# A change to a kernel

A Trainium2 kernel in raw Bass. Each change is traced through the code before it is run; then its result is given, and at the end why.

## The inputs

From the reference program:

~~~python
kernel_name = 'mk_gnn_preln_d4_gnn_r64_4281f3'
~~~

The reference program's inputs, by name, type and shape:

~~~text
x: float32 [100000, 64]
src: int32 [50000]
dst: int32 [50000]
edge_attr_16: float32 [50000, 16]
edge_type_4: int32 [50000]
edge_weight1: float32 [50000, 1]
node_type_2: int32 [100000]
L0_gnn_w1_l: float32 [64, 128]
L0_gnn_w1_r: float32 [64, 128]
L0_gnn_w1_e: float32 [1, 128]
L0_gnn_att1: float32 [8, 16]
L0_gnn_b1: float32 [128]
L0_gnn_w2_l: float32 [128, 128]
L0_gnn_w2_r: float32 [128, 128]
L0_gnn_w2_e: float32 [1, 128]
L0_gnn_att2: float32 [2, 64]
L0_gnn_b2: float32 [64]
L0_gnn_wc: float32 [64, 64]
L0_gnn_bc: float32 [64]
L0_gnn_ln_g: float32 [64]
L0_gnn_ln_b: float32 [64]
L0_gnn_wr: float32 [64, 64]
L0_gnn_br: float32 [64]
L0_gnn_lnr_g: float32 [64]
L0_gnn_lnr_b: float32 [64]
L1_gnn_W: float32 [64, 64]
L1_gnn_a: float32 [1, 128]
L2_gnn_weight: float32 [8, 64, 64]
L2_gnn_w_comp: float32 [16, 8]
L2_gnn_bias: float32 [1, 64]
L3_gnn_W_l: float32 [64, 64]
L3_gnn_b_l: float32 [64]
L3_gnn_W_r: float32 [64, 64]
L3_gnn_b_r: float32 [64]
L3_gnn_W_e: float32 [16, 64]
L3_gnn_att: float32 [4, 16]
L3_gnn_bias: float32 [64]
L3_gnn_gamma: float32 [64]
L3_gnn_beta: float32 [64]
~~~

## The kernel

This version passes the check below. Parts that the changes do not touch are left out, as marked.

~~~python
from contextlib import ExitStack
import concourse.bass as bass
from concourse import mybir
ALU = mybir.AluOpType
ACT = mybir.ActivationFunctionType
F32 = mybir.dt.float32
I32 = mybir.dt.int32
BF16 = mybir.dt.bfloat16
X = mybir.AxisListType.X
P = 128
N, D = 100000, 64
E = 50000
CH = 512
J = CH // P
NCH = -(-E // CH)
EP = NCH * CH
EF = EP // P
U = 2
# ... lines 19 to 28 left out
class Chain:
    def __init__(self, eng, sem, per_step):
        self.eng, self.sem, self.per = eng, sem, per_step
    def at(self, it):
        self.base, self.n = it * self.per, 0
    def __call__(self, ins):
        self.n += 1
        ins.then_inc(self.sem, 1)
        self.eng.wait_ge(self.sem, self.base + self.n)
    def done(self):
        assert self.n == self.per, (self.n, self.per)
def steps(eng, body, last=NIT):
    body(0, True)
    with eng.Fori(1, last) as it:
        body(it, False)
def hold(eng, turn, *waits):
    for sem, value in waits:
        eng.wait_ge(sem, value)
        eng.sem_inc(turn, 1)
def rows(dram, n):
# ... lines 49 to 54 stand in the diff
    return dram[bass.ds(n * CH, CH)].unsqueeze(0).partition_broadcast(parts)
def flow(eng, stages, total=NCH, slots=2):
    stages = [(s[0], s[1], total if len(s) < 3 else s[2]) for s in stages]
    lag = max(s for s, _, _ in stages)
    first = -(-(lag + slots) // slots) * slots
    last = total // slots * slots
    def step(t):
        for s, fn, chunks in stages:
            n = t - s
            if 0 <= n < chunks:
                fn(n, n % slots, n // slots, n >= slots)
    for t in range(first):
        step(t)
    with eng.Fori(first // slots, last // slots) as i:
        for u in range(slots):
            for s, fn, _ in stages:
                n = i * slots + (u - s)
                fn(n, (u - s) % slots, i + (u - s) // slots, True)
    for t in range(last, total + lag):
        step(t)
def later(n, least=1):
    return not isinstance(n, int) or n >= least
def chunks_of(k, slots, total=NCH):
    return len(range(k, total, slots))
def bcast(ap, n):
    return ap.unsqueeze(2).to_broadcast([ap.shape[0], ap.shape[1], n])
class Mem:
# ... lines 82 to 89 left out
    def sb(self, name, shape, dt=F32):
        return self.ctx.enter_context(self.nc.sbuf_tensor(f"{self.tag}_{name}", shape, dt))
    def ps(self, name, shape, dt=F32):
        return self.ctx.enter_context(self.nc.psum_tensor(f"{self.tag}_{name}", shape, dt))
    def sem(self, name):
        self.semaphores.append(self.nc.alloc_semaphore(f"{self.tag}_{name}"))
        return self.semaphores[-1]
    def sems(self, name, n=U):
        return [self.sem(f"{name}{i}") for i in range(n)]
def setup_block(nc, a, T, C):
    with ExitStack() as ctx:
# ... lines 101 to 109 left out
        fn = m.sb("fn", [P, EF])
        st = m.sb("st", [P, EF])
# ... lines 112 to 181 left out
        def _(sp):
# ... lines 183 to 207 left out
            for dram, sbt in ((T["SRC"], srci), (T["DST"], dstg), (T["SCAT"], scat), (T["POS"], pos), (T["START"], st),
                              (T["KEEP"], keep), (T["ENDM"], en), (T["ET"], etf)):
                sp.dma_start(full(dram), sbt[:, :]).then_inc(stores, 16)
# ... lines 211 to 218 left out
            sp.dma_start(T["EA"][16:18, :].rearrange("a (b c) -> a b c", c=CH * 7),
                         ones[:, :].unsqueeze(1).to_broadcast([2, NCH // 7, CH * 7])).then_inc(stores, 16)
# ... lines 221 to 225 left out
            sp.dma_start(T["SSRC"][0:1].unsqueeze(0), minus[:, :]).then_inc(stores, 16)
# ... lines 227 to 229 left out
        def _(act):
            act.wait_ge(pads, 1)
            n = 0
            def load(dst, src):
                act.dma_start(dst, src).then_inc(wl, 16)
                return 1
# ... lines 236 to 251 left out
            for name, key in (("lng", "L0_gnn_ln_g"), ("lnb", "L0_gnn_ln_b"), ("lrg", "L0_gnn_lnr_g"), ("lrb", "L0_gnn_lnr_b"),
                              ("gamma", "L3_gnn_gamma"), ("beta", "L3_gnn_beta"), ("bias3", "L3_gnn_bias")):
                n += load(C[name][:, :], a[key].unsqueeze(0).partition_broadcast(P))
            n += load(C["bias2"][:, :], a["L2_gnn_bias"].partition_broadcast(P))
            for name, w, b in (("wca", "L0_gnn_wc", "L0_gnn_bc"), ("wra", "L0_gnn_wr", "L0_gnn_br")):
                n += load(C[name][0:D, :], a[w])
                n += load(C[name][D:D + 1, :], a[b].unsqueeze(0))
# ... lines 259 to 265 stand in the diff
                    n += load(C["cstk"][32 * r + 8 * q:32 * r + 8 * q + 8, 16 * q:16 * q + 16], comp)
            for name, key, H, W in (("att1b", "L0_gnn_att1", 8, 16), ("att2b", "L0_gnn_att2", 2, 64), ("att3b", "L3_gnn_att", 4, 16)):
                for h in range(H):
                    n += load(C[name][h * W:(h + 1) * W, h:h + 1], a[key][h].unsqueeze(1))
            act.wait_ge(wl, 16 * n)
PART_OPS = 5
def three_parts(nc, ch, x, parts, rest):
# ... lines 273 to 278 left out
def index_block(nc, a, T, C):
    with ExitStack() as ctx:
# ... lines 281 to 283 left out
        s_in, s_sc = m.sems("in"), m.sems("sc")
        lpt, ntt, tab = (m.sb(x, [P, NTAB], I32) for x in ("lpt", "ntt", "tab"))
        s_nt, s_tl, s_tc, s_tab, s_clr = (m.sem(x) for x in "nt tl tc tab clr".split())
        NTF = N // NTAB
        turn = m.sem("turn")
# ... lines 289 to 298 left out
        s_sort, s_seed, s_cl, s_ld, s_tq, s_tp, s_tr, sorted_, s_so = (
            m.sem(x) for x in "sort seed cl ld tq tp tr sorted so".split())
# ... lines 301 to 303 left out
        def _(sp):
            def positions(it, first):
                for k in range(U):
                    if not first:
                        sp.wait_ge(s_sc[k], 16 * J * it)
                    sp.dma_start(si[k][:, :], words(T["SCAT"], it * U + k)).then_inc(s_in[k], 16)
                    sp.dma_start(pv[k][:, :], words(T["POS"], it * U + k)).then_inc(s_in[k], 16)
            sp.wait_ge(s_clr, 1)
            sp.dma_start(ntt[0:NTF, :], a["node_type_2"][0:NTF * NTAB].rearrange("(p f) -> p f", f=NTAB)).then_inc(s_nt, 16)
            sp.dma_start(ntt[NTF:NTF + 1, 0:N - NTF * NTAB], a["node_type_2"][NTF * NTAB:N].unsqueeze(0)).then_inc(s_nt, 16)
# ... lines 314 to 405 left out
                        last = nc.tensor.transpose(bank[:, b * P:(b + 1) * P], tile_[:, b * P:(b + 1) * P], C["ident"][:, :])
                last.then_inc(s_tp, 1)
        @block.scalar
        def _(act):
            act.wait_ge(s_cl, 1)
            act.dma_start(srcs[0:full, :], a["src"][0:full * SF].rearrange("(p f) -> p f", f=SF)).then_inc(s_ld, 16)
            act.dma_start(srcs[full:full + 1, 0:E - full * SF], a["src"][full * SF:E].unsqueeze(0)).then_inc(s_ld, 16)
            for n, cur in enumerate(current_at_turns()):
                act.wait_ge(s_tp, n + 1)
                nc.scalar.activation(key[cur][:, :], bk[:, :], ACT.Copy)
                nc.scalar.activation(pay[cur][:, :], bp[:, :], ACT.Copy).then_inc(s_tr, 1)
def positions_block(nc, T):
    with ExitStack() as ctx:
        m = Mem(nc, ctx, "po")
        full = lambda t: t.rearrange("(p f) -> p f", f=EF)
# ... lines 421 to 427 stand in the diff
        def _(sp):
# ... lines 429 to 449 stand in the diff
def row_moments(nc, x, bn):
    for g in range(x.shape[1]):
        last = nc.vector.bn_stats(bn[:, g, :], x[:, g, :])
    return last
def norm_factors(nc, ch, bn, sm, ready):
    v = nc.vector
    me, ve, mo, vo = (bn[:, :, i] for i in (1, 2, 4, 5))
    mean2, t1, t2, var, y = (sm[:, i, :] for i in range(5))
    v.tensor_tensor(mean2, me, mo, ALU.add)
    v.tensor_tensor(t2, ve, vo, ALU.add)
    ch(v.tensor_tensor(t1, me, mo, ALU.subtract))
    ch(v.tensor_tensor(var, t1, t1, ALU.mult))
    ch(v.scalar_tensor_tensor(t1, var, 16.0, t2, ALU.mult, ALU.add))
    ch(v.tensor_scalar(var, t1, 1.0 / D, EPS, ALU.mult, ALU.add))
    ch(v.tensor_scalar(t1.bitcast(I32), var.bitcast(I32), 1, None, ALU.logical_shift_right))
    ch(v.tensor_scalar(y.bitcast(I32), t1.bitcast(I32), -1.0, RSQRT_SEED, ALU.mult, ALU.add))
    for _ in range(3):
        ch(v.tensor_tensor(t1, y, y, ALU.mult))
        ch(v.scalar_tensor_tensor(t2, t1, -0.5, var, ALU.mult, ALU.mult))
        ch(v.scalar_tensor_tensor(y, t2, 1.5, y, ALU.add, ALU.mult))
    v.scalar_tensor_tensor(sm[:, 5, :], mean2, -0.5, y, ALU.mult, ALU.mult).then_inc(ready, 1)
def gat_block(nc, a, T, C, tag, H, R, wide):
    with ExitStack() as ctx:
        m = Mem(nc, ctx, tag)
        W = P if wide else D
        SL = 4
        L = 2 if wide else 3
        slots = range(SL)
        NE = 18 if tag == "g" else 9
        ix = [m.sb(f"ix{k}", [P, 2, J], I32) for k in slots]
# ... lines 480 to 482 left out
        hT = [m.sb(f"hT{k}", [P, CH]) for k in slots]
# ... lines 484 to 497 left out
        if not wide:
            bn = m.sb("bn", [P, J * 2, 6])
            sm = m.sb("sm", [P, 6, J * 2])
            hn = [m.sb(f"hn{k}", [P, J, 2, D]) for k in slots]
# ... lines 502 to 504 left out
        if tag == "g":
            xb = [m.sb(f"xb{k}", [P, J, 2, D]) for k in slots]
        bT, bZ, bX, bS, bF0, bF1, bF2, bO = (m.ps(f"bank{b}", [P, CH]) for b in range(8))
        s_ix, s_g, s_xb, s_ext, s_start, s_st, s_xst = (m.sems(x, SL) for x in "ix g xb ext start st xst".split())
# ... lines 509 to 511 left out
        split = lambda t: t.rearrange("r (p j) -> r p j", j=J)
# ... lines 513 to 672 left out
        def _(act):
# ... lines 674 to 695 left out
            def features(n, k, q, old):
# ... lines 697 to 701 left out
                else:
                    f(xl[k][:, :], bZ[D:P, :] if tag == "g" else bX[:, :], ACT.Identity,
                      bias=C["bl3" if tag == "g" else "b1"][:, 0:1]).then_inc(S["xl"], 1)
# ... lines 705 to 738 left out
        def _(pe):
            mm, tr = nc.tensor.matmul, nc.tensor.transpose
            wz, we, att, sel = ((C["wz1"], C["we1p"], C["att1b"], C["sel8"]) if tag == "a" else
                                (None, C["we2p"], C["att2b"], C["sel2"]) if tag == "b" else
                                (C["wz3"], C["we3"], C["att3b"], C["sel4"]))
            def turn(n, k, q, old):
# ... lines 745 to 758 left out
                last.then_inc(S["hT"], 1)
# ... lines 760 to 779 left out
            def factors(n, k, q, old):
# ... lines 781 to 784 left out
                mm(bF1[0:R, :], sel[:, :], ex[k][:, 1, :], start=True, stop=True).then_inc(S["b"], 1)
# ... lines 786 to 798 left out
            flow(pe, stages, slots=SL)
def weights_block(nc, T, C):
    with ExitStack() as ctx:
        m = Mem(nc, ctx, "we")
        ab = m.sb("ab", [D, 2, P])
        pi = m.sb("pi", [P, 1], I32)
        p5 = m.sb("p5", [P, 1], I32)
# ... lines 806 to 812 stand in the diff
        s_ch, s_parts = m.sem("ch"), m.sem("parts")
        block = ctx.enter_context(nc.Block())
        @block.sync
        def _(sp):
            sp.wait_ge(s_ch, 1 + PART_OPS)
            for l, name in enumerate(("we1p", "we2p")):
                for row in range(9):
                    sp.dma_start(C[name][row:row + 1, :], parts[row // 3][0:1, l * P:(l + 1) * P]).then_inc(s_parts, 16)
# ... lines 821 to 825 left out
        def _(dve):
            v = nc.vector
            ch = Chain(dve, s_ch, 1 + PART_OPS)
            ch.at(0)
            v.tensor_copy(wrow[:, 0:P], C["we1"][:, :])
            ch(v.tensor_copy(wrow[:, P:2 * P], C["we2"][:, :]))
            three_parts(nc, ch, wrow, parts, rest)
            for q in range(2):
                last = v.tensor_copy(ab[:, q, :], C["a1"][:, q:q + 1].to_broadcast([D, P]))
            last.then_inc(s_ab, 1)
# ... lines 836 to 842 stand in the diff
            v.tensor_copy(C["w1t"][:, :], pt[:, :])
            v.tensor_copy(C["wft"][:, :, :], pf[:, :, :]).then_inc(s_end, 1)
        @block.tensor
        def _(pe):
            pe.wait_ge(s_ab, 1)
# ... lines 848 to 855 stand in the diff
        m = Mem(nc, ctx, "m")
        SL = 4
        four, two = range(SL), range(2)
        hr = [m.sb(f"hr{k}", [P, J, D]) for k in four]
        h = [m.sb(f"h{k}", [D + 1, CH]) for k in four]
        g1T = [m.sb(f"g1T{k}", [D + 1, CH]) for k in four]
        bn = m.sb("bn", [P, 2 * J, 6])
        sm = m.sb("sm", [P, 6, 2 * J])
        xn = [[m.sb(f"xn{l}{k}", [P, J, D]) for k in four] for l in two]
        xs = [[m.sb(f"xs{l}{k}", [P, J, D]) for k in four] for l in two]
# ... lines 866 to 870 left out
        s_hr, s_st = m.sems("hr", SL), m.sems("st", SL)
        s_th, s_h = m.sem("th"), m.sem("h")
        s_mm, s_xn, s_sc, s_g, s_bn = ([m.sem(f"{x}{l}") for l in two] for x in "mm xn sc g bn".split())
        s_t, s_gT, s_d1, s_one, s_pturn, s_f, s_chn = (m.sem(x) for x in "t gT d1 one pturn f chn".split())
        s_chs = [m.sem(f"chs{l}") for l in two]
# ... lines 876 to 878 left out
        def _(sp):
            def load(n, k, q, old):
                if old:
                    sp.wait_ge(s_th, n - SL + 1)
                sp.dma_start(hr[k][:, :, :], rows(T["HR"], n)).then_inc(s_hr[k], 16)
            flow(sp, [(0, load)], slots=SL)
        @block.tensor
        def _(pe):
# ... lines 887 to 892 left out
                    last = nc.tensor.transpose(ph[k % 2][:, j * P:(j + 1) * P], hr[k][:, j, :], C["ident"][:, :])
                last.then_inc(s_th, 1)
            def first(n, k, q, old):
                pe.wait_ge(s_h, n + 1)
# ... lines 897 to 902 left out
            def turn(n, k, q, old):
# ... lines 904 to 907 left out
                    last = nc.tensor.transpose(pt[k % 2][:, j * P:(j + 1) * P], g[0][k][:, j, :], C["ident"][:, :])
# ... lines 909 to 919 left out
        def _(dve):
# ... lines 921 to 929 left out
            def moments(l):
                def fn(n, k, q, old):
                    dve.wait_ge(s_mm[l], n + 1)
                    row_moments(nc, pa[l][k % 2], bn[:, l * J:(l + 1) * J, :]).then_inc(s_bn[l], 1)
                    dve.wait_ge(s_bn[l], n + 1)
# ... lines 935 to 944 left out
            def scale(l):
                gb, bb = (C[x][:, :].unsqueeze(1).to_broadcast([P, J, D]) for x in gain[l])
                def fn(n, k, q, old):
                    gains[l].at(n)
                    dve.wait_ge(s_xn[l], n + 1)
                    if old:
                        dve.wait_ge(s_g[l], n - SL + 1)
                    gains[l](v.tensor_tensor(xs[l][k][:, :, :], xn[l][k][:, :, :], gb, ALU.mult))
                    v.tensor_tensor(xs[l][k][:, :, :], xs[l][k][:, :, :], bb, ALU.add).then_inc(s_sc[l], 1)
                    gains[l].done()
# ... lines 955 to 971 left out
                def fn(n, k, q, old):
                    act.wait_ge(s_f, n + 1 + 3 * l)
                    if old:
                        act.wait_ge(s_sc[l], n - SL + 1)
                    for j in range(J):
                        last = f(xn[l][k][:, j, :], pa[l][k % 2][:, j, :], ACT.Identity,
                                 bias=sm[:, 5, l * J + j:l * J + j + 1], scale=sm[:, 4, l * J + j:l * J + j + 1])
                    last.then_inc(s_xn[l], 1)
                return fn
            def gelu(l):
                def fn(n, k, q, old):
                    act.wait_ge(s_sc[l], n + 1)
                    if old:
                        act.wait_ge(s_d1, n - SL + 1)
                    f(g[l][k][:, :, :], xs[l][k][:, :, :], ACT.Gelu).then_inc(s_g[l], 1)
# ... lines 987 to 1002 left out
        two = range(2)
        ix = [m.sb(f"ix{k}", [P, 2, J], I32) for k in two]
        dg = [m.sb(f"dg{k}", [P, J, 2, D]) for k in two]
        xb = [m.sb(f"xb{k}", [P, J, 2, D]) for k in two]
        xs = [m.sb(f"xs{k}", [P, J, 2, D]) for k in two]
        hn = [m.sb(f"hn{k}", [P, J, 2 * D]) for k in two]
# ... lines 1009 to 1011 left out
        bn = m.sb("bn", [P, J * 2, 6])
        sm = m.sb("sm", [P, 6, J * 2])
        s_ix, s_g, s_ld, s_dd, s_hs, s_es = (m.sems(x, 2) for x in "ix g ld dd hs es".split())
        s_xs, s_f, s_hn, s_e, s_ch, s_che, s_turn = (m.sem(x) for x in "xs f hn e ch che turn".split())
# ... lines 1016 to 1019 left out
            def load(n, k, q, old):
                if old:
                    sp.wait_ge(s_g[k], NG * q)
                sp.dma_start(ix[k][:, 0, :], words(T["PSRC"], n)).then_inc(s_ix[k], 16)
                sp.dma_start(ix[k][:, 1, :], words(T["PDST"], n)).then_inc(s_ix[k], 16)
                if old:
                    sp.wait_ge(s_xs, n - 1)
                sp.dma_start(xb[k][:, :, :, :], rows(T["XSD"], n).rearrange("p j (s d) -> p j s d", s=2)
                             ).then_inc(s_ld[k], 16)
# ... lines 1029 to 1095 left out
        SL = 4
        ix = [m.sb(f"ix{k}", [P, J], I32) for k in range(SL)]
        val = [m.sb(f"val{k}", [P, J]) for k in range(SL)]
        s_ix, s_g, s_st = (m.sems(x, SL) for x in "ix g st".split())
        s_turn = m.sem("turn")
# ... lines 1101 to 1104 left out
            def load(n, k, q, old):
                if old:
                    sp.wait_ge(s_g[k], 16 * J * q)
                sp.dma_start(ix[k][:, :], words(T["EID"], n)).then_inc(s_ix[k], 16)
                if not gather:
                    sp.dma_start(val[k][:, :], words(T["SA"], n)).then_inc(s_ix[k], 16)
# ... lines 1111 to 1147 left out
        s_ld, s_st, s_ch, s_pe, s_up, s_ex, s_exd = (m.sem(x) for x in "ld st ch pe up ex exd".split())
# ... lines 1149 to 1162 left out
                    last = nc.tensor.transpose(prow[:, q, :], col[:, q:q + 1], C["ident"][:, :])
# ... lines 1164 to 1166 left out
                nc.tensor.transpose(pcol[:, :], carry[:, lo:lo + P], C["ident"][0:1, 0:1]).then_inc(s_pe, 1)
# ... lines 1168 to 1180 left out
            ch(v.tensor_scalar(B["last"][:, :], B["nlast"][:, :], -1.0, BIG, ALU.add, ALU.mult))
# ... lines 1182 to 1211 left out
def mix_block(nc, T, C):
    with ExitStack() as ctx:
        m = Mem(nc, ctx, "e")
        SL = 4
        four = range(SL)
        hs = [m.sb(f"hs{k}", [P, J, D]) for k in four]
        al = [m.sb(f"al{k}", [P, J]) for k in four]
        kp = [m.sb(f"kp{k}", [D, CH]) for k in four]
        dd = [m.sb(f"dd{k}", [P, J, D]) for k in four]
        mg = [m.sb(f"mg{k}", [P, J, D]) for k in four]
        ag = [m.sb(f"ag{k}", [D, CH]) for k in four]
# ... lines 1223 to 1228 left out
        s_ld, s_st = m.sems("ld", SL), m.sems("st", SL)
        s_mg, s_t, s_ag, s_w, s_ng, s_ex, s_o, s_ch, s_clear, s_pturn = (
            m.sem(x) for x in "mg t ag w ng ex o ch clear pturn".split())
        block = ctx.enter_context(nc.Block())
        split = lambda t: t.rearrange("r (p j) -> r p j", j=J)
        @block.sync
        def _(sp):
            def load(n, k, q, old):
                if old:
                    sp.wait_ge(s_o, n - SL + 1)
                for dst, src in ((hs[k][:, :, :], rows(T["HS"], n)), (al[k][:, :], words(T["AL"], n)),
                                 (kp[k][:, :], line(T["KEEP"], n, D)), (dd[k][:, :, :], rows(T["D1D"], n))):
                    sp.dma_start(dst, src).then_inc(s_ld[k], 16)
            flow(sp, [(0, load)], slots=SL)
        @block.vector
        def _(dve):
# ... lines 1245 to 1255 left out
            def sums(n, k, q, old):
# ... lines 1257 to 1261 left out
                v.tensor_tensor_scan(ag[k][:, :], kp[k][:, :], pt[k % 2][:, :], ag[(k - 1) % SL][:, CH - 1:CH],
                                     ALU.mult, ALU.add).then_inc(s_ag, 1)
# ... lines 1264 to 1266 left out
            def result(n, k, q, old):
# ... lines 1268 to 1270 left out
                if old:
                    dve.wait_ge(s_st[k], 16 * q)
                v.scalar_tensor_tensor(o[k][:, :, :], t[k][:, :, :], -1.0, dd[k][:, :, :], ALU.add, ALU.add
                                       ).then_inc(s_o, 1)
# ... lines 1275 to 1277 left out
        def _(pe):
            def turn(n, k, q, old):
# ... lines 1280 to 1283 left out
                    last = nc.tensor.transpose(split(pt[k % 2][:, :])[:, :, j], mg[k][:, j, :], C["ident"][:, :])
                last.then_inc(s_t, 1)
            def project(n, k, q, old):
                pe.wait_ge(s_ag, n + 1)
                if old:
                    pe.wait_ge(s_o, n - SL + 1)
                for j in range(J):
                    last = nc.tensor.matmul(pw[k][:, j, :], split(ag[k][:, :])[:, :, j], C["w1t"][:, :],
                                            start=True, stop=True)
# ... lines 1293 to 1295 left out
        def _(act):
# ... lines 1297 to 1299 left out
            def store(n, k, q, old):
                act.wait_ge(s_o, n + 1)
                act.dma_start(rows(T["D2"], n), o[k][:, :, :]).then_inc(s_st[k], 16)
            flow(act, [(4, store), (3, exponents)], slots=SL)
            for k in four:
                act.wait_ge(s_st[k], 16 * chunks_of(k, SL))
            act.dma_start(T["D2"][SENT:SENT + 1, :], T["D1"][SENT:SENT + 1, :]).then_inc(s_st[0], 16)
            act.wait_ge(s_st[0], 16 * chunks_of(0, SL) + 16)
# ... lines 1308 to 1477 stand in the diff
        m = Mem(nc, ctx, "fs")
        s_a, s_d = m.sem("a"), m.sem("d")
        block = ctx.enter_context(nc.Block())
        @block.vector
        def _(dve):
            nc.vector.tensor_tensor(C["c3row"][:, :], C["c3row"][:, :], C["bias2"][0:1, :], ALU.add).then_inc(s_a, 1)
        @block.sync
        def _(sp):
            sp.wait_ge(s_a, 1)
            sp.dma_start(T["D3"][SENT:SENT + 1, :], C["c3row"][:, :]).then_inc(s_d, 16)
            sp.wait_ge(s_d, 16)
            sp.dma_start(C["c3"][:, :], T["D3"][SENT].unsqueeze(0).partition_broadcast(P)).then_inc(s_d, 16)
            sp.wait_ge(s_d, 32)
def batch_block(nc, T, C):
    F = 56
    NC = EF // F
    with ExitStack() as ctx:
        m = Mem(nc, ctx, "bn")
        em = m.sb("em", [P, EF])
        ag = [m.sb(f"ag{i}", [P, F, D]) for i in range(2)]
        q = [m.sb(f"q{i}", [P, F, D]) for i in range(2)]
        sq = [m.sb(f"sq{i}", [P, F, D]) for i in range(2)]
        part = m.sb("part", [P, 2, NC, D])
        tot = m.sb("tot", [P, 2, D])
        t = m.sb("t", [P, 6, D])
        ps = m.ps("ps", [P, 2 * D])
        s_em, s_q, s_sq, s_r, s_ch, s_pe = (m.sem(x) for x in "em q sq r ch pe".split())
        s_ld = m.sems("ld", 2)
# ... lines 1506 to 1508 left out
        def _(sp):
            sp.dma_start(em[:, :], T["ENDM"].rearrange("(p f) -> p f", f=EF)).then_inc(s_em, 16)
            for c in range(NC):
                if c >= 2:
                    sp.wait_ge(s_q, c - 1)
                sp.dma_start(ag[c % 2][:, :, :], ag_v[:, c * F:(c + 1) * F, :]).then_inc(s_ld[c % 2], 16)
# ... lines 1515 to 1561 left out
            ch(v.tensor_tensor(C["k1"][:, :], y, C["gamma"][:, :], ALU.mult))
            ch(v.tensor_tensor(t1, mean, C["bias3"][:, :], ALU.add))
            ch(v.tensor_tensor(t2, C["bias3"][:, :], t1, ALU.subtract))
            ch(v.tensor_tensor(t1, t2, C["k1"][:, :], ALU.mult))
            ch(v.tensor_tensor(C["k0"][:, :], t1, C["beta"][:, :], ALU.add))
def nodes_block(nc, a, out, C):
    G = 20
    NR = P * G
    NF = N // NR
    PT = (N - NF * NR) // G
    SL = 3
    assert NF % SL == 0 and (NF * P + PT) * G == N
    with ExitStack() as ctx:
        m = Mem(nc, ctx, "n")
        x, x3, h, t, gl, y = ([m.sb(f"{name}{k}", [P, G, D]) for k in range(SL)] for name in "x x3 h t gl y".split())
        bn = m.sb("bn", [P, G, 6])
        sm = m.sb("sm", [P, 6, G])
        s_ld, s_st = m.sems("ld", SL), m.sems("st", SL)
        s_x3, s_f, s_h, s_t, s_gl, s_y, s_ch = (m.sem(q) for q in "x3 f h t gl y ch".split())
        block = ctx.enter_context(nc.Block())
        parts = lambda n: PT if isinstance(n, int) and n == NF else P
# ... lines 1583 to 1589 left out
            def load(n, k, q, old):
                if old:
                    sp.wait_ge(s_x3, n - SL + 1)
                sp.dma_start(x[k][0:parts(n), :, :], rows_of(a["x"], n)).then_inc(s_ld[k], 16)
# ... lines 1594 to 1601 left out
                nc.gpsimd.tensor_tensor(x3[k][0:np_, :, :], x[k][0:np_, :, :], bc("c3", np_), ALU.add).then_inc(s_x3, 1)
# ... lines 1603 to 1621 left out
                v.tensor_tensor(t[k][0:np_, :, :], h[k][0:np_, :, :], bc("k0", np_), ALU.add).then_inc(s_t, 1)
# ... lines 1623 to 1630 left out
        def _(act):
            f = nc.scalar.activation
            def normed(n, k, q, old):
# ... lines 1634 to 1637 left out
                for g in range(G):
                    last = f(h[k][0:np_, g, :], x3[k][0:np_, g, :], ACT.Relu,
                             bias=sm[0:np_, 5, g:g + 1], scale=sm[0:np_, 4, g:g + 1])
# ... lines 1641 to 1647 left out
            def store(n, k, q, old):
# ... lines 1649 to 1654 left out
def targets_block(nc, T, out, C):
    with ExitStack() as ctx:
        m = Mem(nc, ctx, "o")
        SL = 4
        four = range(SL)
        ix = [m.sb(f"ix{k}", [P, J], I32) for k in four]
        ag, h, x3, t1, t2, t3, gl, y = ([m.sb(f"{n}{k}", [P, J, D]) for k in four] for n in
                                        "ag h x3 t1 t2 t3 gl y".split())
        s_ld, s_sc = m.sems("ld", SL), m.sems("sc", SL)
        s_t, s_gl, s_y, s_ch, s_turn, s_spturn = (m.sem(q) for q in "t gl y ch turn spturn".split())
        block = ctx.enter_context(nc.Block())
        @block.sync
        def _(sp):
            def load(n, k, q, old):
                if old:
                    hold(sp, s_spturn, (s_y, n - SL + 1), (s_sc[k], 16 * J * q))
                for dst, src in ((ix[k][:, :], words(T["SCAT"], n)), (ag[k][:, :, :], rows(T["AG"], n)),
                                 (h[k][:, :, :], rows(T["HN3"], n)), (x3[k][:, :, :], rows(T["X3"], n))):
                    sp.dma_start(dst, src).then_inc(s_ld[k], 16)
            flow(sp, [(0, load)], slots=SL)
        @block.vector
        def _(dve):
            v = nc.vector
            ch = Chain(dve, s_ch, 2)
            k1, k0 = (C[w][:, :].unsqueeze(1).to_broadcast([P, J, D]) for w in ("k1", "k0"))
# ... lines 1680 to 1686 left out
            def result(n, k, q, old):
# ... lines 1688 to 1693 left out
        def _(act):
            def gelu(n, k, q, old):
                act.wait_ge(s_t, n + 1)
# ... lines 1697 to 1699 left out
        def _(pool):
# ... lines 1701 to 1707 left out
            for k in four:
                pool.wait_ge(s_sc[k], 16 * J * chunks_of(k, SL))
# ... lines 1710 to 1715 left out
def program(nc, a, out):
    T = {}
    def table(name, shape, dt=F32):
        T[name] = nc.dram_tensor(f"t_{name}", shape, dt, kind="Internal").ap()
# ... lines 1720 to 1726 left out
    table("EA", [18, EP])
    table("XSD", [EP, 2 * D])
    table("SSRC", [SORTED + 2])
    table("EID", [SORTED], I32)
    table("EL", [SORTED])
    table("AL", [SORTED])
    table("H1", [EP, P])
# ... lines 1734 to 1740 stand in the diff
        C = {name: m.sb(name, shape) for name, shape in (
            ("ident", [P, P]), ("sel8", [8, P]), ("sel2", [2, P]), ("sel4", [4, D]), ("att1b", [P, 8]),
            ("att2b", [P, 2]), ("att3b", [D, 4]), ("ones_row", [1, P]), ("wz1", [P, P]), ("we1", [1, P]),
            ("wl2", [P, P]), ("wr2", [P, P]), ("we2", [1, P]), ("wz3", [P, P]), ("we3", [18, P]), ("b1", [P, 1]),
            ("b2", [D, 1]),
# ... lines 1746 to 1753 stand in the diff
        weights_block(nc, T, C)
        index_block(nc, a, T, C)
        gat_block(nc, a, T, C, "a", 8, P, False)
        positions_block(nc, T)
        gat_block(nc, a, T, C, "b", 2, P, True)
        mlp_block(nc, T, C)
# ... lines 1760 to 1787 left out
~~~

## The check

Each version is built for the chip and then run in the instruction-level simulator with its race detector on. The run must end, and the outputs must be finite and agree with the reference within bounds. A version can fail by a data race, a semaphore race, a deadlock, NaN or inf, wrong values, a read of memory that it has not written, or a refusal by the build. The simulator fills memory that was never written with NaN and refuses most reads of bytes that still belong to an earlier tile. The race detector takes semaphore waits and drains, with what follows from them, as order. Queue order serves between TensorE's matmuls and transposes, except in the row-tile case below; on another engine it does not order a compute instruction's write after an earlier compute instruction's read, whatever the distance. It also counts as data races, when nothing orders them, two engines on one PSUM bank and 32-partition quadrant, reads included; two matmuls from different row tiles of one tiling mode into one bank and quadrant; and two Pool instructions in which different Q7 cores both read or both write the same 16 partitions, the cores being counted from each operand's start partition. A wait on an engine's compute instruction covers its earlier compute instructions. Most reads of SBUF or PSUM bytes last written under another tensor's name are refused, padding included.

## Change 1, to the kernel above

~~~diff
--- before.py
+++ after.py
@@ -49,6 +49,12 @@
     return dram[bass.ds(n * CH, CH), :].rearrange("(p j) d -> p j d", j=J)
 def words(dram, n):
     return dram[bass.ds(n * CH, CH)].rearrange("(p j) -> p j", j=J)
+def rows_of_two(dram, n):
+    return dram[bass.ds(n * 2 * CH, 2 * CH), :].rearrange("(u p j) d -> p u j d", u=2, j=J)
+def words_of_two(dram, n):
+    return dram[bass.ds(n * 2 * CH, 2 * CH)].rearrange("(u p j) -> p u j", u=2, j=J)
+def line_of_two(dram, n, parts):
+    return dram[bass.ds(n * 2 * CH, 2 * CH)].unsqueeze(0).partition_broadcast(parts)
 def cols(dram, n):
     return dram[:, bass.ds(n * CH, CH)]
 def line(dram, n, parts):
@@ -259,7 +265,9 @@
             n += load(C["w1"][:, :], a["L1_gnn_W"])
             for q in range(2):
                 n += load(C["a1"][:, q:q + 1], a["L1_gnn_a"][0, q * D:(q + 1) * D].unsqueeze(1))
-            n += load(C["wflat"][:, :, :], a["L2_gnn_weight"].rearrange("b i o -> (b i o)").rearrange("(q p i) -> p q i", p=P, i=D))
+            for q in range(4):
+                n += load(C["wflat"][:, q % 2, q // 2, :],
+                          a["L2_gnn_weight"].rearrange("b i o -> (b i o)").rearrange("(q p i) -> q p i", p=P, i=D)[q])
             comp = a["w_comp_t"]
             for r in range(4):
                 for q in range(4):
@@ -421,7 +429,7 @@
         raw = [m.sb(f"raw{i}", [P, EF], I32) for i in range(2)]
         at = [m.sb(f"at{i}", [P, EF], I32) for i in range(2)]
         kind = [m.sb(f"kind{i}", [P, EF], I32) for i in range(2)]
-        et, part, rel = (m.sb(x, [P, EF]) for x in ("et", "part", "rel"))
+        et, ks, rel = (m.sb(x, [P, EF]) for x in ("et", "ks", "rel"))
         s_ld, s_ch, s_done, s_st = (m.sem(x) for x in "ld ch done st".split())
         block = ctx.enter_context(nc.Block())
         @block.sync
@@ -429,21 +437,21 @@
             for t, name in ((raw[0], "VSRC"), (raw[1], "VDST"), (et, "ET")):
                 sp.dma_start(t[:, :], full(T[name])).then_inc(s_ld, 16)
             sp.wait_ge(s_done, 1)
-            for t, name in ((at[0], "PSRC"), (at[1], "PDST"), (rel, "REL")):
+            for t, name in ((at[0], "PSRC"), (at[1], "PDST"), (rel, "REL"), (ks, "KS")):
                 sp.dma_start(full(T[name]), t[:, :]).then_inc(s_st, 16)
-            sp.wait_ge(s_st, 48)
+            sp.wait_ge(s_st, 64)
         @block.vector
         def _(dve):
             v = nc.vector
-            ch = Chain(dve, s_ch, 2)
+            ch = Chain(dve, s_ch, 1)
             ch.at(0)
             dve.wait_ge(s_ld, 48)
             for i in range(2):
                 v.tensor_scalar(at[i][:, :], raw[i][:, :], 1, None, ALU.logical_shift_right)
                 last = v.tensor_scalar(kind[i][:, :], raw[i][:, :], 1, None, ALU.bitwise_and)
             ch(last)
-            ch(v.scalar_tensor_tensor(part[:, :], kind[0][:, :], 8.0, et[:, :], ALU.mult, ALU.add))
-            v.scalar_tensor_tensor(rel[:, :], kind[1][:, :], 4.0, part[:, :], ALU.mult, ALU.add).then_inc(s_done, 1)
+            v.tensor_copy(ks[:, :], kind[0][:, :])
+            v.scalar_tensor_tensor(rel[:, :], kind[1][:, :], 4.0, et[:, :], ALU.mult, ALU.add).then_inc(s_done, 1)
             ch.done()
 LN_OPS = 15
 RSQRT_SEED = float(0x5F3759DF)
@@ -806,7 +814,7 @@
         s_ab, s_iota, s_p5, s_pe, s_end = (m.sem(x) for x in "ab iota p5 pe end".split())
         pw = m.ps("pw", [P, P])
         pt = m.ps("pt", [D, D])
-        pf = m.ps("pf", [D, 4, P])
+        pf = m.ps("pf", [P, 2, P])
         wrow = m.sb("wrow", [1, 2 * P])
         parts = [m.sb(f"part{i}", [1, 2 * P], BF16) for i in range(3)]
         rest = [m.sb(f"rest{i}", [1, 2 * P]) for i in range(2)]
@@ -836,7 +844,7 @@
             dve.wait_ge(s_iota, 1)
             v.tensor_scalar(p5[:, :], pi[:, :], 5, None, ALU.logical_shift_right).then_inc(s_p5, 1)
             dve.wait_ge(s_p5, 1)
-            for q in range(4):
+            for q in range(2):
                 v.tensor_scalar(C["relp"][:, q:q + 1], p5[:, :], float(4 * q), None, ALU.add)
             dve.wait_ge(s_pe, 1)
             v.tensor_copy(C["wb"][:, :], pw[:, :])
@@ -848,8 +856,8 @@
             for q in range(2):
                 nc.tensor.matmul(pw[:, q * D:(q + 1) * D], ab[:, q, :], C["w1"][:, :], start=True, stop=True)
             nc.tensor.transpose(pt[:, :], C["w1"][:, :], C["ident"][0:D, 0:D])
-            for q in range(4):
-                last = nc.tensor.transpose(pf[:, q, :], C["wflat"][:, q, :], C["ident"][:, :])
+            for q in range(2):
+                last = nc.tensor.transpose(pf[:, q, :], C["wflat"][:, q, :, :].rearrange("p c i -> p (c i)"), C["ident"][:, :])
             last.then_inc(s_pe, 1)
 def mlp_block(nc, T, C):
     with ExitStack() as ctx:
@@ -1308,170 +1316,198 @@
 def relation_block(nc, T, C):
     with ExitStack() as ctx:
         m = Mem(nc, ctx, "f")
-        two = range(2)
-        ix = [m.sb(f"ix{k}", [P, J], I32) for k in two]
-        dg = [m.sb(f"dg{k}", [P, J, D]) for k in two]
-        xb = [m.sb(f"xb{k}", [P, J, D]) for k in two]
-        xs = [m.sb(f"xs{k}", [P, J, D]) for k in two]
-        hn = [m.sb(f"hn{k}", [P, J, D]) for k in two]
-        hT = [m.sb(f"hT{k}", [D, CH]) for k in two]
-        rl = [m.sb(f"rl{k}", [P, CH]) for k in two]
-        kp = [m.sb(f"kp{k}", [D, CH]) for k in two]
-        d2 = [m.sb(f"d2{k}", [P, J, D]) for k in two]
-        d2b = [m.sb(f"d2b{k}", [P, J, D]) for k in two]
-        sel = [[m.sb(f"sel{k}{g}", [P, CH]) for g in range(4)] for k in two]
-        ag = [m.sb(f"ag{k}", [D, CH]) for k in two]
-        o = [m.sb(f"o{k}", [P, J, D]) for k in two]
+        SL = 4
+        NB = NCH // 2
+        G = 2 * J
+        four, two = range(SL), range(2)
+        ix = [m.sb(f"ix{k}", [P, 2, J], I32) for k in four]
+        dg = [m.sb(f"dg{k}", [P, 2, J, D]) for k in four]
+        xb = [m.sb(f"xb{k}", [P, 2, J, D]) for k in four]
+        ks = [m.sb(f"ks{k}", [P, 2, J]) for k in four]
+        xs = [m.sb(f"xs{k}", [P, 2, J, D]) for k in two]
+        hn = [m.sb(f"hn{k}", [P, 2, J, 2, D]) for k in two]
+        hT = [m.sb(f"hT{k}", [P, 2, CH]) for k in two]
+        rl = [m.sb(f"rl{k}", [P, 2, CH]) for k in two]
+        kp = [m.sb(f"kp{k}", [D, 2, CH]) for k in two]
+        d2 = [m.sb(f"d2{k}", [P, 2, J, D]) for k in two]
+        d2b = m.sb("d2b", [P, 2, J, D])
+        sel = [[[m.sb(f"sel{k}{u}{g}", [P, CH]) for g in two] for u in two] for k in two]
+        ag = [m.sb(f"ag{k}", [D, 2, CH]) for k in two]
+        o = [m.sb(f"o{k}", [P, 2, J, D]) for k in two]
         srow = m.sb("srow", [1, D])
-        bn = m.sb("bn", [P, J, 6])
-        sm = m.sb("sm", [P, 6, J])
-        b_turn = m.ps("turn", [P, CH])
-        b_v = [m.ps(f"v{g}", [P, CH]) for g in range(4)]
-        b_m = [m.ps(f"m{k}", [P, CH]) for k in two]
-        b_back = m.ps("back", [P, CH])
-        s_ix, s_g, s_xb, s_rl, s_kp, s_d2, s_st = (m.sems(x, 2) for x in "ix g xb rl kp d2 st".split())
-        s_xs, s_f, s_hn, s_t, s_h, s_v, s_sel, s_m, s_ag, s_b, s_o, s_ch, s_cho, s_turn, s_end, s_pturn = (
-            m.sem(x) for x in "xs f hn t h v sel m ag b o ch cho turn end pturn".split())
+        bn = m.sb("bn", [P, G, 6])
+        sm = m.sb("sm", [P, 6, G])
+        by_kind = m.sb("bykind", [P, 2, 2, G])
+        b_turn = [m.ps(f"turn{u}", [P, CH]) for u in two]
+        b_v = [m.ps(f"v{g}", [P, CH]) for g in two]
+        b_m = [m.ps(f"m{u}", [P, CH]) for u in two]
+        b_back = [m.ps(f"back{k}", [P, 2, J, D]) for k in two]
+        s_ix, s_g, s_xb = (m.sems(x, SL) for x in "ix g xb".split())
+        s_rl, s_kp, s_d2, s_st = (m.sems(x, 2) for x in "rl kp d2 st".split())
+        s_xs, s_n, s_f, s_hn, s_t, s_h, s_v, s_sel, s_m, s_ag, s_b, s_o, s_ch, s_cho, s_turn, s_end, s_pturn = (
+            m.sem(x) for x in "xs n f hn t h v sel m ag b o ch cho turn end pturn".split())
         block = ctx.enter_context(nc.Block())
         split = lambda t: t.rearrange("r (p j) -> r p j", j=J)
+        counted = lambda n, k, q: 2 * q + k // 2 + 1
         @block.sync
         def _(sp):
             def load(n, k, q, old):
                 if old:
-                    sp.wait_ge(s_g[k], 16 * J * q)
-                sp.dma_start(ix[k][:, :], words(T["PSRC"], n)).then_inc(s_ix[k], 16)
-                if old:
-                    sp.wait_ge(s_xs, n - 1)
-                sp.dma_start(xb[k][:, :, :], rows(T["XSD"], n)[:, :, 0:D]).then_inc(s_xb[k], 16)
+                    sp.wait_ge(s_g[k], 16 * G * q)
+                sp.dma_start(ix[k][:, :, :], words_of_two(T["PSRC"], n)).then_inc(s_ix[k], 16)
+                if old:
+                    sp.wait_ge(s_f, n - SL + 1)
+                for u in two:
+                    sp.dma_start(xb[k][:, u, :, :], rows_of_two(T["XSD"], n)[:, u, :, 0:D]).then_inc(s_xb[k], 16)
+                sp.dma_start(ks[k][:, :, :], words_of_two(T["KS"], n)).then_inc(s_xb[k], 16)
             def relations(n, k, q, old):
-                if old:
+                if later(n, 2):
                     sp.wait_ge(s_sel, 4 * (n - 1))
-                sp.dma_start(rl[k][:, :], line(T["REL"], n, P)).then_inc(s_rl[k], 16)
+                sp.dma_start(rl[k % 2][:, :, :].rearrange("p u c -> p (u c)"), line_of_two(T["REL"], n, P)).then_inc(s_rl[k % 2], 16)
             def keeps(n, k, q, old):
-                if old:
-                    sp.wait_ge(s_ag, n - 1)
-                sp.dma_start(kp[k][:, :], line(T["KEEP"], n, D)).then_inc(s_kp[k], 16)
+                if later(n, 2):
+                    sp.wait_ge(s_ag, 2 * (n - 1))
+                sp.dma_start(kp[k % 2][:, :, :].rearrange("p u c -> p (u c)"), line_of_two(T["KEEP"], n, D)).then_inc(s_kp[k % 2], 16)
             def before(n, k, q, old):
-                if old:
+                if later(n, 2):
                     sp.wait_ge(s_o, n - 1)
-                sp.dma_start(d2[k][:, :, :], rows(T["D2"], n)).then_inc(s_d2[k], 16)
-            flow(sp, [(0, load), (4, before), (3, keeps), (1, relations)])
+                sp.dma_start(d2[k % 2][:, :, :, :], rows_of_two(T["D2"], n)).then_inc(s_d2[k % 2], 16)
+            flow(sp, [(0, load), (3, before), (2, keeps), (1, relations)], total=NB, slots=SL)
         @block.gpsimd
         def _(pool):
             def gather(n, k, q, old):
                 hold(pool, s_turn, (s_ix[k], 16 * (q + 1)))
                 if old:
-                    hold(pool, s_turn, (s_xs, n - 1))
-                for j in range(J):
-                    nc.gpsimd.indirect_dma_start(
-                        dg[k][:, j, :], None, T["D2"],
-                        bass.IndirectOffsetOnAxis(ap=ix[k][:, j:j + 1], axis=0)).then_inc(s_g[k], 16)
-            flow(pool, [(0, gather)])
+                    hold(pool, s_turn, (s_xs, n - SL + 1))
+                for u in two:
+                    for j in range(J):
+                        nc.gpsimd.indirect_dma_start(
+                            dg[k][:, u, j, :], None, T["D2"],
+                            bass.IndirectOffsetOnAxis(ap=ix[k][:, u, j:j + 1], axis=0)).then_inc(s_g[k], 16)
+            flow(pool, [(0, gather)], total=NB, slots=SL)
         @block.vector
         def _(dve):
             v = nc.vector
             for k in two:
-                last = v.memset(ag[k][:, :], 0.0)
+                last = v.memset(ag[k][:, :, :], 0.0)
             last.then_inc(s_end, 1)
             dve.wait_ge(s_end, 1)
-            ch, cho = Chain(dve, s_ch, 1 + LN_OPS), Chain(dve, s_cho, 1)
-            b2 = C["bias2"][:, :].unsqueeze(1).to_broadcast([P, J, D])
+            ch, cho = Chain(dve, s_ch, 2 + LN_OPS), Chain(dve, s_cho, 1)
+            b2 = C["bias2"][:, :].unsqueeze(1).to_broadcast([P, G, D])
+            flat = lambda t: t.rearrange("p u j d -> p (u j) d")
             def norm(n, k, q, old):
                 ch.at(n)
-                dve.wait_ge(s_g[k], 16 * J * (q + 1))
-                dve.wait_ge(s_xb[k], 16 * (q + 1))
-                if old:
+                dve.wait_ge(s_g[k], 16 * G * (q + 1))
+                dve.wait_ge(s_xb[k], 48 * (q + 1))
+                if later(n, 2):
                     dve.wait_ge(s_hn, n - 1)
-                v.tensor_tensor(xs[k][:, :, :], dg[k][:, :, :], xb[k][:, :, :], ALU.add).then_inc(s_xs, 1)
+                v.tensor_tensor(xs[k % 2][:, :, :, :], dg[k][:, :, :, :], xb[k][:, :, :, :], ALU.add).then_inc(s_xs, 1)
                 dve.wait_ge(s_xs, n + 1)
-                ch(row_moments(nc, xs[k], bn))
+                ch(row_moments(nc, flat(xs[k % 2][:, :, :, :]), bn))
+                norm_factors(nc, ch, bn, sm, s_n)
+                dve.wait_ge(s_n, n + 1)
                 if later(n):
                     dve.wait_ge(s_hn, n)
-                norm_factors(nc, ch, bn, sm, s_f)
+                of_source = ks[k][:, :, :].rearrange("p u j -> p (u j)").unsqueeze(1).to_broadcast([P, 2, G])
+                ch(v.tensor_tensor(by_kind[:, 1, :, :], sm[:, 4:6, :], of_source, ALU.mult))
+                v.tensor_tensor(by_kind[:, 0, :, :], sm[:, 4:6, :], by_kind[:, 1, :, :], ALU.subtract).then_inc(s_f, 1)
                 ch.done()
             def select(n, k, q, old):
-                dve.wait_ge(s_rl[k], 16 * (q + 1))
-                if old:
-                    dve.wait_ge(s_m, n - 1)
-                for g in range(4):
-                    dve.wait_ge(s_v, n * 4 + g + 1)
-                    v.scalar_tensor_tensor(sel[k][g][:, :], rl[k][:, :], C["relp"][:, g:g + 1], b_v[g][:, :],
-                                           ALU.is_equal, ALU.mult).then_inc(s_sel, 1)
+                dve.wait_ge(s_rl[k % 2], 16 * counted(n, k, q))
+                for u in two:
+                    if later(n, 2):
+                        dve.wait_ge(s_m, 2 * (n - 2) + u + 1)
+                    for g in two:
+                        dve.wait_ge(s_v, 4 * n + 2 * u + g + 1)
+                        v.scalar_tensor_tensor(sel[k % 2][u][g][:, :], rl[k % 2][:, u, :], C["relp"][:, g:g + 1], b_v[g][:, :],
+                                               ALU.is_equal, ALU.mult).then_inc(s_sel, 1)
             def sums(n, k, q, old):
-                dve.wait_ge(s_m, n + 1)
-                dve.wait_ge(s_kp[k], 16 * (q + 1))
-                if later(n):
-                    dve.wait_ge(s_ag, n)
-                if old:
+                dve.wait_ge(s_kp[k % 2], 16 * counted(n, k, q))
+                if later(n, 2):
                     dve.wait_ge(s_b, n - 1)
-                v.tensor_tensor_scan(ag[k][:, :], kp[k][:, :], b_m[k][0:D, :], ag[1 - k][:, CH - 1:CH],
-                                     ALU.mult, ALU.add).then_inc(s_ag, 1)
+                for u in two:
+                    dve.wait_ge(s_m, 2 * n + u + 1)
+                    before = ag[1 - k % 2][:, 1, CH - 1:CH] if u == 0 else ag[k % 2][:, 0, CH - 1:CH]
+                    if u or later(n):
+                        dve.wait_ge(s_ag, 2 * n + u)
+                    v.tensor_tensor_scan(ag[k % 2][:, u, :], kp[k % 2][:, u, :], b_m[u][0:D, :], before,
+                                         ALU.mult, ALU.add).then_inc(s_ag, 1)
             def result(n, k, q, old):
                 cho.at(n)
-                dve.wait_ge(s_d2[k], 16 * (q + 1))
-                cho(v.tensor_tensor(d2b[k][:, :, :], d2[k][:, :, :], b2, ALU.add))
+                dve.wait_ge(s_d2[k % 2], 16 * counted(n, k, q))
+                if later(n):
+                    dve.wait_ge(s_o, n)
+                cho(v.tensor_tensor(flat(d2b[:, :, :, :]), flat(d2[k % 2][:, :, :, :]), b2, ALU.add))
                 dve.wait_ge(s_b, n + 1)
-                if old:
-                    dve.wait_ge(s_st[k], 16 * q)
-                v.tensor_tensor(o[k][:, :, :], d2b[k][:, :, :],
-                                b_back[:, 0:J * D].rearrange("p (j d) -> p j d", j=J), ALU.add).then_inc(s_o, 1)
+                if later(n, 2):
+                    dve.wait_ge(s_st[k % 2], 16 * (counted(n, k, q) - 1))
+                v.tensor_tensor(o[k % 2][:, :, :, :], d2b[:, :, :, :], b_back[k % 2][:, :, :, :], ALU.add).then_inc(s_o, 1)
                 cho.done()
-            flow(dve, [(5, result), (4, sums), (1, norm), (2, select)])
+            flow(dve, [(4, result), (2, select), (3, sums), (1, norm)], total=NB, slots=SL)
         @block.tensor
         def _(pe):
             def turn(n, k, q, old):
                 hold(pe, s_pturn, (s_hn, n + 1))
+                for u in two:
+                    if later(n):
+                        hold(pe, s_pturn, (s_h, 2 * (n - 1) + u + 1))
+                    for j in range(J):
+                        last = nc.tensor.transpose(split(b_turn[u][:, :])[:, :, j],
+                                                   hn[k % 2][:, u, j, :, :].rearrange("p c d -> p (c d)"), C["ident"][:, :])
+                    last.then_inc(s_t, 1)
+            def vectors(n, k, u):
+                pe.wait_ge(s_h, 2 * n + u + 1)
+                for g in two:
+                    if u or later(n):
+                        pe.wait_ge(s_sel, 4 * n + 2 * u + g - 1)
+                    nc.tensor.matmul(b_v[g][:, :], C["wft"][:, g, :], hT[k % 2][:, u, :], start=True, stop=True).then_inc(s_v, 1)
+            def compose(n, k, u):
                 if later(n):
-                    hold(pe, s_pturn, (s_h, n))
-                for j in range(J):
-                    last = nc.tensor.transpose(split(b_turn[0:D, :])[:, :, j], hn[k][:, j, :], C["ident"][:, :])
-                last.then_inc(s_t, 1)
-            def vectors(n, k, q, old):
-                pe.wait_ge(s_h, n + 1)
-                for g in range(4):
-                    if later(n):
-                        pe.wait_ge(s_sel, n * 4 + (g - 3))
-                    nc.tensor.matmul(b_v[g][:, :], C["wft"][:, g, :], hT[k][:, :], start=True, stop=True).then_inc(s_v, 1)
-            def compose(n, k, q, old):
-                if old:
-                    pe.wait_ge(s_ag, n - 1)
-                for g in range(4):
-                    pe.wait_ge(s_sel, n * 4 + g + 1)
-                    last = nc.tensor.matmul(b_m[k][0:D, :], C["cstk"][:, :], sel[k][g][:, :],
-                                            start=(g == 0), stop=(g == 3))
+                    pe.wait_ge(s_ag, 2 * (n - 1) + u + 1)
+                for g in two:
+                    pe.wait_ge(s_sel, 4 * n + 2 * u + g + 1)
+                    last = nc.tensor.matmul(b_m[u][0:D, :], C["cstk"][:, :], sel[k % 2][u][g][:, :],
+                                            start=(g == 0), stop=(g == 1))
                 last.then_inc(s_m, 1)
             def turn_back(n, k, q, old):
-                hold(pe, s_pturn, (s_ag, n + 1))
-                if later(n):
-                    hold(pe, s_pturn, (s_o, n))
-                for j in range(J):
-                    last = nc.tensor.transpose(b_back[:, j * D:(j + 1) * D], split(ag[k][:, :])[:, :, j],
-                                               C["ident"][0:D, 0:D])
+                hold(pe, s_pturn, (s_ag, 2 * n + 2))
+                if later(n, 2):
+                    hold(pe, s_pturn, (s_o, n - 1))
+                for u in two:
+                    for j in range(J):
+                        last = nc.tensor.transpose(b_back[k % 2][:, u, j, :], split(ag[k % 2][:, u, :])[:, :, j],
+                                                   C["ident"][0:D, 0:D])
                 last.then_inc(s_b, 1)
-            flow(pe, [(2, turn), (3, compose), (2, vectors), (4, turn_back)])
+            first_half, second_half = ((lambda n, k, q, old, fn=fn, u=u: fn(n, k, u)) for fn, u in ((vectors, 0), (vectors, 1)))
+            first_sum, second_sum = ((lambda n, k, q, old, u=u: compose(n, k, u)) for u in two)
+            flow(pe, [(2, turn), (2, first_half), (3, first_sum), (2, second_half), (3, second_sum), (3, turn_back)],
+                 total=NB, slots=SL)
         @block.scalar
         def _(act):
             f = nc.scalar.activation
             def normed(n, k, q, old):
                 act.wait_ge(s_f, n + 1)
-                if old:
-                    act.wait_ge(s_t, n - 1)
-                for j in range(J):
-                    last = f(hn[k][:, j, :], xs[k][:, j, :], ACT.Relu, bias=sm[:, 5, j:j + 1], scale=sm[:, 4, j:j + 1])
+                if later(n, 2):
+                    act.wait_ge(s_t, 2 * (n - 1))
+                for g in range(G):
+                    for c in two:
+                        last = f(hn[k % 2][:, g // J, g % J, c, :], xs[k % 2][:, g // J, g % J, :], ACT.Relu,
+                                 bias=by_kind[:, c, 1, g:g + 1], scale=by_kind[:, c, 0, g:g + 1])
                 last.then_inc(s_hn, 1)
             def turned(n, k, q, old):
-                act.wait_ge(s_t, n + 1)
-                if old:
-                    act.wait_ge(s_v, 4 * (n - 1))
-                f(hT[k][:, :], b_turn[0:D, :], ACT.Copy).then_inc(s_h, 1)
+                for u in two:
+                    act.wait_ge(s_t, 2 * n + u + 1)
+                    if later(n, 2):
+                        act.wait_ge(s_v, 4 * (n - 2) + 2 * u + 2)
+                    f(hT[k % 2][:, u, :], b_turn[u][:, :], ACT.Copy).then_inc(s_h, 1)
             def store(n, k, q, old):
                 act.wait_ge(s_o, n + 1)
-                act.dma_start(rows(T["D3"], n), o[k][:, :, :]).then_inc(s_st[k], 16)
-            flow(act, [(2, turned), (1, normed), (5, store)])
+                act.dma_start(rows_of_two(T["D3"], n), o[k % 2][:, :, :, :]).then_inc(s_st[k % 2], 16)
+            flow(act, [(2, turned), (1, normed), (4, store)], total=NB, slots=SL)
             for k in two:
-                act.wait_ge(s_st[k], 16 * (NCH // 2))
+                act.wait_ge(s_st[k], 16 * chunks_of(k, 2, NB))
             act.dma_start(srow[:, :], T["D2"][SENT:SENT + 1, :]).then_inc(s_st[0], 16)
-            act.wait_ge(s_st[0], 16 * (NCH // 2) + 16)
+            act.wait_ge(s_st[0], 16 * chunks_of(0, 2, NB) + 16)
             f(C["c3row"][:, :], srow[:, :], ACT.Copy).then_inc(s_end, 1)
             act.wait_ge(s_end, 2)
     with ExitStack() as ctx:
@@ -1734,7 +1770,7 @@
     table("HR", [EP, D])
     for name in ("D1", "D2", "D3", "D1D", "HS", "AG", "X3", "HN3"):
         table(name, [EP, D])
-    for name in ("SE", "SA", "REL"):
+    for name in ("SE", "SA", "REL", "KS"):
         table(name, [EP])
     with ExitStack() as ctx:
         m = Mem(nc, ctx, "c")
@@ -1746,8 +1782,8 @@
             ("b1row", [1, P]), ("brow", [1, P]), ("cstk", [P, D]), ("ones_sq", [P, P]),
             ("lng", [P, D]), ("lnb", [P, D]), ("lrg", [P, D]), ("lrb", [P, D]), ("gamma", [P, D]), ("beta", [P, D]),
             ("bias3", [P, D]), ("bias2", [P, D]), ("wca", [D + 1, D]), ("wra", [D + 1, D]), ("w1", [D, D]),
-            ("a1", [D, 2]), ("wflat", [P, 4, D]), ("w1t", [D, D]), ("wb", [P, P]), ("wft", [D, 4, P]),
-            ("relp", [P, 4]), ("c3row", [1, D]), ("c3", [P, D]), ("k1", [P, D]), ("k0", [P, D]), ("bl3", [D, 1]))}
+            ("a1", [D, 2]), ("wflat", [P, 2, 2, D]), ("w1t", [D, D]), ("wb", [P, P]), ("wft", [P, 2, P]),
+            ("relp", [P, 2]), ("c3row", [1, D]), ("c3", [P, D]), ("k1", [P, D]), ("k0", [P, D]), ("bl3", [D, 1]))}
         for name in ("we1p", "we2p"):
             C[name] = m.sb(name, [9, P], BF16)
         setup_block(nc, a, T, C)
~~~

### Trace

1. Hunks in order.
 - New helpers `rows_of_two`, `words_of_two`, `line_of_two`: views of 1024 DRAM rows.
 - `wflat`: four loads into [P,2,2,D] on `wl`.
 - `positions_block`: `part` becomes `ks`, a fourth store, chain length 1, and `rel` without the `8.0*kind[0]` term.
 - `weights_block`: `pf` [P,2,P], two transposes, two `relp` columns.
 - `relation_block`: rewritten for 49 double chunks. It has 4-slot loads, 2-slot work buffers, and banks `turn0-1`, `v0-1`, `m0-1`, `back0-1`.
 - DRAM table `KS`; shapes of `wflat`, `wft`, `relp`.

2. Constants: NCH = 98, EP = 50176, EF = 392, NB = 49. With slots 4 and lag 3 or 4, `first` = 8, the loop covers t = 8..47, and the tail begins at 48. The pool has lag 0, so `first` = 4. Chunk 48 lies in every tail, and 49*1024 = 50176 = EP, so no view overruns.

3. Setup. Old q block (128 rows of 64) lands in `wflat[:, q % 2, q // 2, :]`, shape [P,D] on both sides. Each call adds 1 to `n`, so `act.wait_ge(wl, 16 * n)` follows the new count.

4. Algebra. Before, relation = 8*kind0 + 4*kind1 + et, matched against p5 + 4q. Now `rel` = 4*kind1 + et, matched by two columns. The transpose of `(c i)` puts kind c at rows 64c..64c+63 of `wft[:, g, :]`, holding old q = 2c+g. `hn[..., c, :]` must be zero for the other kind. `by_kind[:,1]` = factors*ks and `by_kind[:,0]` = factors minus that, so the idle half is relu(x*0 + 0) = 0. The active half has scale `sm[:,4]` and bias `sm[:,5]` intact, since ks is 0 or 1. The ET pad values are in left-out lines; real edges keep their selection.

5. `positions_block`. `ch(last)` waits for the second bitwise op and thereby all earlier ones. `tensor_copy` converts int32 kind to F32 `ks`; `rel` follows and raises `s_done`, which covers the copy. Chain count is 1 = 1. Four stores give 64, as waited, and KS is full: 128*392.

6. `weights_block`. `pf` takes 256 fp32 = 1 KiB, within a bank. Both transposes are [128,128] with the full identity and fill every element of `pf`; `s_pe` precedes the `wft` copy, of equal shape.

7. Space. Bytes per partition: ix and ks 256; dg 8192; xb 8192; xs 4096; hn 8192; hT 8192; rl 8192; kp 8192; d2 4096; d2b 2048; sel 16384; ag 8192; o 4096; small ones about 768. That is about 89 KB, and the printed constants are only tens of KB more. PSUM: 2+2+2+2 banks of 2 KiB, exactly eight.

8. SP and pool. `load` reuses ix after `s_g[k]` >= 128q, which is q uses of eight gathers of 16. xb and ks wait for `s_f` >= n-3, so norm n-4 is over; `s_f` sits on the last `by_kind` op, after the reads of xb and ks. The three transfers make 48 per use, which norm awaits in full. Could a later use mix increments into that wait? No: load n+4 needs `s_f` of n, after the wait. `dg` is rewritten after `s_xs` >= n-3. The Trainium skill states that only the full DMA count means all data has landed; these waits use full counts.

9. `counted` = 2q + k//2 + 1 equals n//2 + 1: n=0 gives 1, n=6 (q=1,k=2) gives 4, n=48 gives 25. rl, kp and d2 are refilled after select, scan or result of n-2: 4(n-1), 2(n-1), n-1. All match the counters.

10. DVE norm. Chain: 1 for the moments, 15 in `norm_factors`, 1 for `by_kind[:,1]`, so 17 = 2 + LN_OPS. Does norm n+1 overwrite `sm[:,4:6]` under the final subtract of n? DVE queue order is not enough, but `dve.wait_ge(s_xs, n + 1)` waits on a DVE instruction issued after that subtract, and such a wait covers earlier ones. `s_n` covers the write of `sm[:,5]` before it is read. ACT now reads `by_kind`, whose rewrite waits `s_hn` >= n. xs reuse waits `s_hn` >= n-1. Closed.

11. PE and ACT, n=0. Turn writes `b_turn[0]` and `[1]`, s_t = 1, 2. ACT copies each under 2n+u+1. Vectors u=0 fill both `b_v`; u=1 waits `s_sel` >= 1+g, exactly the select of (u=0,g). At n=5, u=0,g=1 the wait is 20, the count after (4, u=1, g=1), the previous reader. hT reuse at n=2,u=1 waits `s_v` >= 4, after vectors (0,1). hn reuse waits `s_t` 2(n-1), both turns of n-2.

12. Banks. PE may write `turn1` while ACT reads `turn0`, or v1 while DVE reads v0; these are distinct banks. The Trainium skill requires two engines to keep off one bank and quadrant together, reads included. `b_m[u]` is rewritten after `s_ag` >= 2(n-1)+u+1, its previous scan. `b_back[k%2]` waits `s_o` >= n-1, result n-2. Accumulation over g=0,1 begins with start at g=0, and no other group opens in `b_m[u]`. Each bank is written from one row tile: `back` from K=64 only, the others from K=128.

13. Scan. At n=0,u=0 the carry is `ag[1][:,1,511]`, zeroed and waited through `s_end`. u=1 waits s_ag >= 1 and reads `ag[0][:,0,511]`; n=1,u=0 waits 2 and reads `ag[0][:,1,511]`. Overwriting ag waits `s_b` >= n-1, and turn_back waits 2n+2, both halves. d2b is single, protected by `s_o` >= n; o by the store count.

14. Deadlock at middle step t. DVE: result(t-4) needs turn_back of PE step t-1; select(t-2) needs both vectors; sums(t-3); norm(t-1). PE runs turn(t-2), first half, first_sum(t-3), second half, second_sum, turn_back(t-3). The second half needs select u=0, already possible after the first half; first_sum needs selects of DVE step t-1. sums then obtains `s_m`, and turn_back obtains `s_ag`. ACT turned(t-2) precedes normed(t-1), which needs only the DVE step's end. SP step t depends on DVE no later than t-1, while DVE step t uses SP step t-1. No cycle appears at the start or in the tail either: missing stages are dropped together.

15. Ends. Stores wait 25 and 24 uses, matching `chunks_of(k, 2, 49)`. The `srow` load raises `s_st[0]` only after that. Operands: the PSUM tensor input is one per DVE instruction; transpose outputs [128,128] with step 4 and [128,64] fit a bank; broadcasts match [P,2,8] and [P,8,64].

16. Weighing. No fault survived. The riskiest new access is the shared single `by_kind`/`sm` pair across trips, closed by `dve.wait_ge(s_hn, n)` and `dve.wait_ge(s_xs, n + 1)`. Remaining doubt lies in left-out helpers and ET padding. The forecast is that this version should pass.

Verdict before the run: it passes the check (chance of passing: 85 in 100).

### Result

The version passed the check. It also gave the right result on a Trainium2 chip.

## Why change 1 passed

A near version deadlocked:

~~~text
DeadlockException: Deadlock detected!
simulate(): machine quiescent with 21 timeline(s) still parked — deadlock:
  Core 0: DVE waits for PE, PE waits for DVE.
  The program has branches, so an instruction said to be still to come may never run.
  Core 0: DVE is stuck at I-12923 (EventSemaphore, just before kernel.py:1433): f_m (Sem128) is 1 and must be >= 2. PE I-14128 (Matmult, kernel.py:1469) would add 1, but comes 3 instructions after I-14122, where PE is stuck; 24 more instructions would add to it.
[cut]
~~~

From that version to this one:

~~~diff
--- before.py
+++ after.py
@@ -1444,5 +1444,5 @@
                 v.tensor_tensor(o[k % 2][:, :, :, :], d2b[:, :, :, :], b_back[k % 2][:, :, :, :], ALU.add).then_inc(s_o, 1)
                 cho.done()
-            flow(dve, [(4, result), (3, sums), (1, norm), (2, select)], total=NB, slots=SL)
+            flow(dve, [(4, result), (2, select), (3, sums), (1, norm)], total=NB, slots=SL)
         @block.tensor
         def _(pe):
~~~

One place that could break was the order of the DVE stages. The tensor queue runs `second_half` of chunk n+1 before `second_sum` of chunk n. The second half reuses the `b_v` banks, so it waits `pe.wait_ge(s_sel, 4 * n + 2 * u + g - 1)` for the first-half selects of its own chunk. This version's `flow(dve, [(4, result), (2, select), (3, sums), (1, norm)], ...)` issues those selects before `sums` waits for `second_sum`.

The near version put `sums` before `select`. At step 3 `sums` of chunk 0 passes u=0, then needs `s_m` at 2; the message has f_m at 1, with DVE waiting for at least 2. `second_sum(0)` stands behind `second_half(1)`, whose first `s_sel` wait is `s_sel` >= 4 + 2 + 0 - 1 = 5. Select of chunk 0 has given only 4, and select of chunk 1 stands behind the blocked `sums`. The message gives DVE and PE waiting for each other; that PE's I-14122 is this `s_sel` wait is likely, as it names no semaphore there.

The rule comes from the code: each queue waits in program order, so no wait may need an increment issued behind it through another queue.

The trace in hindsight. The forecast was right. Step 14 decided it: it put `select` before `sums` and noted that the second half needs select u=0, "already possible after the first half". Step 16 named the shared `by_kind`/`sm` pair as the riskiest access; the near run shows the DVE stage order to be a fragile place.

Two details of step 14 are false. It says normed(t-1) "needs only the DVE step's end"; the code also has `act.wait_ge(s_t, 2 * (n - 1))`, met by the turn of chunk t-3 in PE step t-1. It says "missing stages are dropped together"; at t = 50 `norm` is gone while `select` of chunk 48 runs. Step 4 left ET padding open and step 16 left-out helpers; the pass settles both for this test.

To carry over. When a chunk is split into halves that reuse PSUM banks, follow each second-half wait back through both queues, and check that the consumer freeing the bank is issued before any wait on work queued behind that half.
